# A change to a kernel

A Trainium2 kernel in raw Bass. Each change is traced through the code before it is run; then its result is given, and at the end why.

## The inputs

From the reference program:

~~~python
kernel_name = 'mk_perceiver_d2_seqx_r8_659c73'
~~~

The reference program's inputs, by name, type and shape:

~~~text
x: float32 [128, 32, 128]
ctx_1024: float32 [128, 257, 128]
L0_xattn_qkv_w: float32 [384, 128]
L0_xattn_kv_y_w: float32 [256, 128]
L0_xattn_proj_w: float32 [128, 128]
L0_xattn_proj_b: float32 [128]
L0_xattn_q_norm_w: float32 [8]
L0_xattn_k_norm_w: float32 [8]
L0_attn_Wq: float32 [128, 128]
L0_attn_bq: float32 [128]
L0_attn_Wk: float32 [128, 128]
L0_attn_bk: float32 [128]
L0_attn_Wv: float32 [128, 128]
L0_attn_bv: float32 [128]
L0_attn_Wp: float32 [128, 128]
L0_attn_bp: float32 [128]
L0_attn_lambda_q1: float32 [8, 1, 8]
L0_attn_lambda_k1: float32 [8, 1, 8]
L0_attn_lambda_q2: float32 [8, 1, 8]
L0_attn_lambda_k2: float32 [8, 1, 8]
L0_ffn_gate_w: float32 [64, 128]
L0_ffn_w_gate: float32 [64, 96, 128]
L0_ffn_w_up: float32 [64, 96, 128]
L0_ffn_w_down: float32 [64, 128, 96]
L1_xattn_W_qa: float32 [8, 128, 128]
L1_xattn_b_qa: float32 [8, 128]
L1_xattn_W_ka: float32 [8, 128, 128]
L1_xattn_b_ka: float32 [8, 128]
L1_xattn_W_va: float32 [8, 128, 128]
L1_xattn_b_va: float32 [8, 128]
L1_xattn_W_qt: float32 [8, 128, 128]
L1_xattn_b_qt: float32 [8, 128]
L1_xattn_W_kt: float32 [8, 128, 128]
L1_xattn_b_kt: float32 [8, 128]
L1_xattn_W_vt: float32 [8, 128, 128]
L1_xattn_b_vt: float32 [8, 128]
L1_xattn_W_o: float32 [8, 128, 128]
L1_xattn_b_o: float32 [8, 128]
L1_xattn_W_ffn: float32 [8, 128, 128]
L1_xattn_b_ffn: float32 [8, 128]
L1_xattn_gamma: float32 [8, 128]
L1_xattn_beta: float32 [8, 128]
L1_xattn_gating_factor: float32 [8]
L1_attn_Wq: float32 [128, 128]
L1_attn_bq: float32 [128]
L1_attn_Wk: float32 [128, 128]
L1_attn_bk: float32 [128]
L1_attn_Wv: float32 [128, 128]
L1_attn_bv: float32 [128]
L1_attn_Wo: float32 [128, 128]
L1_attn_bo: float32 [128]
L1_ffn_ln1_g: float32 [128]
L1_ffn_ln1_b: float32 [128]
L1_ffn_w_qkv: float32 [128, 384]
L1_ffn_b_qkv: float32 [384]
L1_ffn_w_o: float32 [128, 128]
L1_ffn_b_o: float32 [128]
L1_ffn_ln2_g: float32 [128]
L1_ffn_ln2_b: float32 [128]
L1_ffn_gate_w: float32 [128, 8]
L1_ffn_gate_b: float32 [8]
L1_ffn_W1: float32 [8, 128, 512]
L1_ffn_b1: float32 [8, 512]
L1_ffn_W2: float32 [8, 512, 128]
L1_ffn_b2: float32 [8, 128]
~~~

## The kernel

This version passes the check below. Parts that the changes do not touch are left out, as marked.

~~~python
import concourse.bass as bass
from concourse import mybir
from contextlib import ExitStack
from concourse.alu_op_type import AluOpType as ALU
FP32 = mybir.dt.float32
FP32R = mybir.dt.float32r
ACT = mybir.ActivationFunctionType
AX = mybir.AxisListType
P = 128
B, N, D = 128, 32, 128
M = 257
BT = P // N
TILES = B // BT
# ... lines 14 to 17 left out
SQUARES = ["x_q", "x_k", "x_v", "c_k", "c_v", "x_o",
# ... lines 19 to 21 left out
           "m_q", "m_k", "m_v", "m_o"]
COLS = ["x_qn", "x_kn", "a_bq", "a_bk",
        "y_bqa", "y_bqas", "y_bqt", "y_bqts", "y_bka", "y_bkas", "y_bkt", "y_bkts", "y_gamma", "y_beta",
# ... lines 25 to 31 stand in the diff
        if k == name:
            return at, w
        at += w
    raise KeyError(name)
def load_four(nc, eng, row, at, top):
    return nc.values_load_multi_w_load_instructions(row[:, at:at + 4], engines=(eng,), min_val=0, max_val=top,
                                                     skip_runtime_bounds_check_because="the table is clamped when it is made")[1]
class Signal:
    def __init__(self, sem, per=1, first=0):
        self.sem, self.per, self.first = sem, per, first
    def upto(self, tile, n=None):
        return tile * self.per + (self.per if n is None else n) + self.first
    def given(self, tile, n=None):
        value = self.upto(tile, n)
        return not isinstance(value, int) or value > 0
def bc(ap, shape):
    return ap.broadcast_to(list(shape))
def copy(pool, out, in_, one):
    for _ in in_.shape[2:]:
        one = one.unsqueeze(1)
    return pool.tensor_tensor(out, in_, bc(one, in_.shape), ALU.mult)
def signals(nc, prefix, names):
    out = {}
    for item in names.split():
        name, *more = item.split(":")
        out[name] = Signal(nc.alloc_semaphore(name=f"{prefix}_{name}"), *map(int, more))
    return out
def release(nc, *groups):
    nc.clear_and_free_semaphores([signal.sem for group in groups for signal in group])
    nc.all_engine_barrier()
# ... lines 62 to 70 left out
    act.activation(dst, log, ACT.Exp, scale=-0.5).then_inc(done.sem, 1)
def moments(dve, S, buf, slots, i, src, n="", after=None, each=True):
# ... lines 73 to 83 left out
    for s, t in slots:
        ins = dve.bn_aggr(mean[:, s, :], stats[:, s, :])
    ins.then_inc(S["mean" + n].sem, 1)
def normalize(dve, S, buf, slots, i, src, dst, n=""):
    _, mean, rstd = buf
# ... lines 89 to 92 left out
def self_attention(nc, sh, prefix, cfg):
    x, W, cols, rows = sh["x"], sh["W"], sh["cols"], sh["rows"]
# ... lines 95 to 100 left out
    GW = HG * (HD + 1)
# ... lines 102 to 108 left out
    S = signals(nc, prefix, "stats mean log rstd normed stats2 mean2 log2 rstd2 normed2 xT_turned xT qk_made q k "
                "kbd q_zeroed v_made vbd scored maxed shifted p inv p_turned pT mixed scaled biased o "
                "o_turned oT projected with_bias done:1:4")
    r = cfg.get("route")
    if r:
# ... lines 114 to 116 left out
        E, TOP, RK = r.E, r.TOP, P + r.E
    with ExitStack() as ctx:
        def sb(name, *shape):
            return ctx.enter_context(nc.sbuf_tensor(f"{prefix}_{name}", [P, SLOTS, *shape], FP32))
# ... lines 121 to 131 left out
        if r:
            def rb(name, *shape):
                return ctx.enter_context(nc.sbuf_tensor(f"{prefix}r_{name}", [P, SLOTS, *shape], FP32))
# ... lines 135 to 144 left out
        ps = ctx.enter_context(nc.psum_tensor(f"{prefix}_ps", [P, SLOTS, 2, WIDE], FP32))
        block = ctx.enter_context(nc.Block())
# ... lines 147 to 150 left out
        def run(eng, start, step, finish):
# ... lines 152 to 166 left out
            def _(sp):
                sp.dma_start(r.gate_w[:, :], r.gate_w_from).then_inc(R["gate_in"].sem, 16)
                if not r.first:
                    sp.dma_start(r.gate_b[:, :], r.gate_b_from.partition_broadcast(P)).then_inc(R["gate_in"].sem, 16)
# ... lines 171 to 212 left out
            def values(slots):
                for s, t in slots:
                    for b in range(BT):
                        for h in range(HG):
                            mm = pe.matmul(ps[h * N:(h + 1) * N, s, 0, b * D:(b + 1) * D],
                                           xT[:, s, b * N:(b + 1) * N], w("v"), start=True, stop=True)
                    mm.then_inc(S["v_made"].sem, 1)
# ... lines 220 to 428 left out
        def _(dve):
# ... lines 430 to 436 left out
            acc = sh["acc"]
# ... lines 438 to 449 left out
            def values(slots):
                for s, t in slots:
                    dve.wait_ge(S["v_made"].sem, S["v_made"].upto(t))
                    v = ps[:, s, 0, :].rearrange("p (b h d) -> p b h d", b=BT, h=H)
                    dve.tensor_tensor(vbd[:, s, :, :, 0:HD], v, bc(quad.unsqueeze(1).unsqueeze(3), (P, BT, H, HD)),
                                      ALU.mult).then_inc(S["vbd"].sem, 1)
# ... lines 456 to 460 left out
            def shift(slots):
# ... lines 462 to 500 left out
            def route_select(j):
                slots, mine, tiles = pair_of(j)
                dve.wait_ge(R["logits_made"].sem, R["logits_made"].upto(slots[-1][1]))
                for s, t in slots:
                    if r.first:
                        ins = dve.tensor_copy(logits[:, s, :], ps[:, s, 0, P:P + E])
                    else:
                        ins = dve.tensor_tensor(logits[:, s, :], ps[:, s, 0, P:P + E], r.gate_b[:, :], ALU.add)
# ... lines 509 to 516 left out
                for s, t in slots:
                    ins = dve.match_replace(marked[:, s, :], top[:, s, :], logits[:, s, :], LOWEST)
# ... lines 519 to 524 left out
            def route_base(j):
                slots, mine, tiles = pair_of(j)
                dve.wait_ge(R["ranked"].sem, R["ranked"].upto(slots[-1][1]))
                for s, t in slots:
                    ins = dve.tensor_tensor(r.bases[:, t, :], ps[:, s, 0, RK:RK + E], sh["region"][:, 0:E], ALU.add)
                ins.then_inc(R["based"].sem, 1)
            def route_rest(j):
# ... lines 532 to 538 left out
                for s, t in slots:
                    ins = dve.max(top8[:, s, :], val[:, s, :])
                ins.then_inc(R["found"].sem, 1)
                dve.wait_ge(R["found"].sem, R["found"].upto(j))
                dve.tensor_scalar(r.idx[:, tiles, :], top8[:, mine, :], -1.0, None, ALU.add).then_inc(R["slots"].sem, 1)
# ... lines 544 to 571 left out
                dve.tensor_reduce(r.share[:, tiles, :].unsqueeze(3), scaled[:, :, :, :], AX.X, ALU.add)\
                    .then_inc(R["share"].sem, 1)
                dve.wait_ge(R["share"].sem, R["share"].upto(j))
            def residual(slots):
                for s, t in slots:
                    dve.wait_ge(S["with_bias"].sem, S["with_bias"].upto(t))
                    dve.tensor_tensor(res[:, t, :], res[:, t, :], y1[:, s, :], ALU.add).then_inc(S["done"].sem, 1)
# ... lines 579 to 584 stand in the diff
                        dve.wait_ge(R["gate_in"].sem, R["gate_in"].upto(0))
                first, second = slots_of(0, 0), slots_of(1, 1)
                measure(0, first)
                norm(0, first)
                measure(1, second)
                values(first)
# ... lines 591 to 635 left out
def differential_weight(nc, dve, sh, lam):
    step = Signal(nc.alloc_semaphore(name="lambda_step"))
# ... lines 638 to 656 left out
def cross_attention_one(nc, sh, d):
    x, W, cols, rows = sh["x"], sh["W"], sh["cols"], sh["rows"]
    ident, quad, pick, batch, same8 = sh["ident"], sh["quad"], sh["pick"], sh["batch"], sh["same8"]
# ... lines 660 to 662 left out
    KEYS = M + N
    UN = 2 * BT
    GW = HG * HD
# ... lines 666 to 669 left out
    S = signals(nc, "x", f"k_made:{BT} k_squared:{BT} kss:{BT} k_log:{BT} k_root:{BT} k:{BT} v_made:{BT} v:{BT} "
                f"kx_in:{BT} scored:{UN} maxed:{UN} exped:{UN} kept:{UN} turned:{UN} pT:{UN} mixed:{UN} "
                "stats mean log rstd normed xT_turned xT qk_made qk_squared qk_kept qkss qk_log qk_root qn kn "
                "q_wide own_made vx vl px_turned pxT mixed_all inv maskinv last_scaled spread masked summed "
                "o_made o_parts oT projected with_bias done")
    ctx_in = [Signal(nc.alloc_semaphore(name=f"x_ctx_in{s}"), 16) for s in range(2)]
    with ExitStack() as ctx:
        def sb(name, *shape):
            return ctx.enter_context(nc.sbuf_tensor(f"x_{name}", [P, *shape], FP32))
# ... lines 679 to 698 left out
        block = ctx.enter_context(nc.Block())
        def run(eng, tile, start, finish):
# ... lines 701 to 710 left out
        def _(sp):
            def load(t, s):
                if S["v_made"].given(t - 2):
                    sp.wait_ge(S["v_made"].sem, S["v_made"].upto(t - 2))
                sp.dma_start(ctxT[:, s, :, :], d["ctx"][:, bass.ds(t * BT, BT), :]).then_inc(ctx_in[s].sem, 16)
            load(0, 0)
            load(1, 1)
            sh["load_later"](sp)
            with sp.Fori(1, TILES // 2) as i:
                load(i * 2, 0)
                load(i * 2 + 1, 1)
            sp.wait_ge(sh["later"].sem, sh["later"].upto(0))
# ... lines 723 to 725 left out
        def _(pe):
            def scores(t, s, u):
# ... lines 728 to 734 left out
                for g in range(2):
                    gg = 2 * p + g
# ... lines 737 to 790 left out
            def values(t, s, j):
                pe.wait_ge(S["k_log"].sem, S["k_log"].upto(t, j + 1))
                for c in range(MC):
                    mm = pe.matmul(ps_y[:, c * D:(c + 1) * D], ctxT[:, s, j, c * P:(c + 1) * P], w("c_v"),
                                   start=True, stop=True)
                mm.then_inc(S["v_made"].sem, 1)
# ... lines 797 to 1024 left out
                copy(pool, kT[:, j % 2, M:KEYS], kn[:, s, j * N:(j + 1) * N], sh["one"]).then_inc(S["kx_in"].sem, 1)
# ... lines 1026 to 1034 left out
                copy(pool, pl[:, s, 2 * p:2 * p + 2, b:b + 1], prob[:, p, :, ML:M], sh["one"]).then_inc(S["kept"].sem, 1)
# ... lines 1036 to 1233 left out
    x, W, cols, rows = sh["x"], sh["W"], sh["cols"], sh["rows"]
    ident, quad, pick, acc = sh["ident"], sh["quad"], sh["pick"], sh["acc"]
# ... lines 1236 to 1244 left out
    S = signals(nc, "y", f"ka_made:{BT} kt_made:{BT} ka_parts:{BT} kt_parts:{BT} ka:{BT} kt:{BT} v_made:{BT} v:{BT} "
                f"scored:{UN} maxed:{UN} exped:{UN} kept:{UN} turned:{UN} pT:{UN} mixed:{UN} "
                "stats mean log rstd normed z_kept xT_turned xT q_made q_parts qa qt wide_a wide_t last_made "
                "vl_biased vl pl_turned plT mixed_all inv maskinv masked o_made oT projected with_bias done "
                "last_zeroed last_kept row_masks:3 w_rounded ctx_rounded:4 ctx_split:4 rope_in gate_in gate_exped gate:4 "
                "weighed summed gathered")
    rows_in = [Signal(nc.alloc_semaphore(name=f"y_rows_in{s}"), 16 * TOP1) for s in range(2)]
    ctx_in = [Signal(nc.alloc_semaphore(name=f"y_ctx_in{s}"), 16) for s in range(2)]
    with ExitStack() as ctx:
        def sb(name, *shape, p=P, dt=FP32):
            return ctx.enter_context(nc.sbuf_tensor(f"y_{name}", [p, *shape], dt))
# ... lines 1256 to 1271 left out
        last, vlb, vl = sb("last", 2, KB), sb("vlb", D, p=KB), sb("vl", 2, BT, D, p=KB)
# ... lines 1273 to 1278 left out
        picked, weighed, summed = sb("picked", 2, TOP1 * D), sb("weighed", TOP1, D), sb("summed", D)
        idy, w8, ys = sh["idy"], sh["w8"], d["ys"]
# ... lines 1281 to 1285 left out
        block = ctx.enter_context(nc.Block())
# ... lines 1287 to 1297 left out
        def _(sp):
            def load(t, s):
                if S["v_made"].given(t - 2):
                    sp.wait_ge(S["v_made"].sem, S["v_made"].upto(t - 2))
                sp.dma_start(ctxT[:, s, :, :], d["ctx"][:, bass.ds(t * BT, BT), :]).then_inc(ctx_in[s].sem, 16)
            sp.dma_start(rope[:, :, :], d["rope"]).then_inc(S["rope_in"].sem, 16)
            sp.dma_start(gate[:, 0:1], d["gating"].partition_broadcast(P)).then_inc(S["gate_in"].sem, 16)
            load(0, 0)
            load(1, 1)
            with sp.Fori(1, TILES // 2) as i:
                load(i * 2, 0)
                load(i * 2 + 1, 1)
        def w_parts(first, last=None):
# ... lines 1311 to 1383 left out
            def values(t, s, j):
                pe.wait_ge(S["kt_parts"].sem, S["kt_parts"].upto(t, j + 1))
                for c in range(MC):
                    mm = products(pe, ps_x[:, c * 2 * D:(c + 1) * 2 * D], ctx_parts(s, j, c * P, (c + 1) * P),
                                  w_parts("y_va", "y_vt"))
                mm.then_inc(S["v_made"].sem, 1)
# ... lines 1390 to 1595 left out
                copy(pool, pl[:, s, p, :, b:b + 1], prob[:, p, :, ML:M], sh["one"]).then_inc(S["kept"].sem, 1)
# ... lines 1597 to 1635 left out
                copy(pool, acc[:, bass.ds(t, 1), :], xn[:, :].unsqueeze(1), sh["one"]).then_inc(S["z_kept"].sem, 1)
# ... lines 1637 to 1644 left out
                copy(pool, w_hi[:, :, :], W[:, SPLIT:SPLIT + NW, :], sh["one"]).then_inc(S["w_rounded"].sem, 1)
# ... lines 1646 to 1878 left out
def feed_forward(nc, sh):
    x, acc, W, cols, rows = sh["x"], sh["acc"], sh["W"], sh["cols"], sh["rows"]
    g, b = COLS.index("y_gamma"), COLS.index("y_beta")
    S = signals(nc, "z", "stats mean log rstd normed turned xT made biased relued done:1:8")
    with ExitStack() as ctx:
        def sb(name, *shape):
            return ctx.enter_context(nc.sbuf_tensor(f"z_{name}", [P, MANY, *shape], FP32))
        stats, mean, rstd, logv = sb("stats", 6), sb("mean", 2), sb("rstd", 1), sb("logv", 1)
        xn, xT, y1, y2 = sb("xn", D), sb("xT", D), sb("y1", D), sb("y2", D)
        ps = ctx.enter_context(nc.psum_tensor("z_ps", [P, MANY, WIDE], FP32))
        block = ctx.enter_context(nc.Block())
        @block.tensor
        def _(pe):
            with pe.Fori(0, TILES // MANY) as i:
                slots = [(s, i * MANY + s) for s in range(MANY)]
                for s, t in slots:
                    pe.wait_ge(S["normed"].sem, S["normed"].upto(t))
                    pe.transpose(ps[:, s, 0:P], xn[:, s, :], sh["ident"]).then_inc(S["turned"].sem, 1)
                for s, t in slots:
                    pe.wait_ge(S["xT"].sem, S["xT"].upto(t))
                    pe.matmul(ps[:, s, P:2 * P], xT[:, s, :], W[:, SQUARES.index("y_f"), :], start=True, stop=True)\
                        .then_inc(S["made"].sem, 1)
        @block.scalar
        def _(act):
            with act.Fori(0, TILES // MANY) as i:
                slots = [(s, i * MANY + s) for s in range(MANY)]
                inverse_root(act, S["mean"], S["log"], S["rstd"], i, mean[:, :, 1:2], logv[:, :, :],
                             rstd[:, :, :], 1.0, sh["eps_ln"])
                for s, t in slots:
                    act.wait_ge(S["turned"].sem, S["turned"].upto(t))
                    act.activation(xT[:, s, :], ps[:, s, 0:P], ACT.Identity, bias=cols[:, b:b + 1],
                                   scale=cols[:, g:g + 1]).then_inc(S["xT"].sem, 1)
                for s, t in slots:
                    act.wait_ge(S["biased"].sem, S["biased"].upto(t))
                    act.activation(y2[:, s, :], y1[:, s, :], ACT.Relu).then_inc(S["relued"].sem, 1)
        @block.gpsimd
        def _(pool):
            with pool.Fori(0, TILES // MANY) as i:
                for s in range(MANY):
                    t = i * MANY + s
                    pool.wait_ge(S["relued"].sem, S["relued"].upto(t))
                    pool.tensor_tensor(x[:, bass.ds(t, 1), :], x[:, bass.ds(t, 1), :], y2[:, s:s + 1, :], ALU.add)\
                        .then_inc(S["done"].sem, 1)
        @block.vector
        def _(dve):
            dve.sem_inc(S["done"].sem, MANY)
            with dve.Fori(0, TILES // MANY) as i:
                slots = [(s, i * MANY + s) for s in range(MANY)]
                moments(dve, S, (stats, mean, rstd), slots, i, lambda s, t: acc[:, t, :])
                normalize(dve, S, (stats, mean, rstd), slots, i, lambda s, t: acc[:, t, :], lambda s, t: xn[:, s, :])
                for s, t in slots:
                    dve.wait_ge(S["made"].sem, S["made"].upto(t))
                    dve.tensor_tensor(y1[:, s, :], ps[:, s, P:2 * P], rows[:, ROWS.index("y_bf"), :], ALU.add)\
                        .then_inc(S["biased"].sem, 1)
    release(nc, S.values())
E1, F1, TOP1 = 64, 96, 8
E2, F2, TOP2 = 8, 512, 2
GROUP = 4
GROUPS = TILES // GROUP
LOWEST = -3e38
REGION = B * N + P
BLOCK = P
BLOCKS, BLOCKS2 = 320, 72
PAIRS = BLOCKS // 2
STARTS = B * N // BLOCK
RING = 8
class Routing:
    def __init__(self, nc, ctx, sh, d, prefix, E, TOP, BLOCKS, LATE, xs, normed, gate_w, gate_b, share=None, idy=None, scale=None, bias=None):
        def sb(name, *shape, dt=FP32, p=P):
            return ctx.enter_context(nc.sbuf_tensor(f"{prefix}_{name}", [p, *shape], dt))
        BF = mybir.dt.bfloat16
        self.prefix, self.E, self.TOP, self.BLOCKS, self.LATE, self.xs = prefix, E, TOP, BLOCKS, LATE, xs
        self.first, self.scale, self.bias = scale is None, scale, bias
        self.gate_w_from, self.gate_b_from = gate_w, gate_b
        self.gate_w, self.gate_b = sb("gate_w", E), sb("gate_b", E)
        self.normed = sb("rows", TILES, D) if normed is None else normed
        self.idx = sb("idx", TILES, 8, dt=mybir.dt.uint32)
        self.idy = sb("idy", TILES, 8, dt=mybir.dt.uint32) if idy is None else idy
        self.share = sb("share", TILES, TOP) if share is None else share
        self.masks, self.bases = sb("masks", TILES, E, dt=BF), sb("bases", TILES, E)
        self.carry, self.carry_bf = sb("carry", E), sb("carry_bf", E, dt=BF)
# ... lines 1960 to 1966 stand in the diff
def place_blocks(nc, sh, r, load):
# ... lines 1968 to 1973 stand in the diff
            return ctx.enter_context(nc.sbuf_tensor(f"{prefix}_{name}", [p, *shape], dt))
        BF = mybir.dt.bfloat16
        cnt, cmp, nb, nb_bf = sb("cnt", 1, p=E), sb("cmp", STARTS, p=E), sb("nb", 1, p=E), sb("nb_bf", P, dt=BF, p=E)
        shift, vals, tops = sb("shift", E), sb("vals", TILES, E), sb("tops", TILES, 8)
        last, ind = sb("last", 1, p=E), sb("ind", BLOCKS, dt=BF, p=E)
        line = sb("line", 4, BLOCKS, p=1)
        tails, zeros = sb("tails", E, dt=mybir.dt.int32, p=1), sb("zeros", D)
        ps = ctx.enter_context(nc.psum_tensor(f"{prefix}_ps", [P, MANY, WIDE], FP32))
        block = ctx.enter_context(nc.Block())
        @block.tensor
        def _(pe):
            pe.matmul(ps[0:E, 0, 0:1], r.carry_bf[:, :], r.ones[:, 0:1], start=True, stop=True)
            pe.matmul(ps[0:1, 4, 0:E], r.ones[:, 0:1], r.carry_bf[:, :], start=True, stop=True)\
                .then_inc(S["counted"].sem, 1)
            pe.wait_ge(S["blocks"].sem, S["blocks"].upto(0))
            pe.matmul(ps[0:E, 1, 0:1], r.upper[0:E, 0:E], nb_bf[:, 0:1], start=True, stop=True)
            pe.matmul(ps[:, 5, 0:E], nb_bf[:, :], r.upper[0:E, 0:E], start=True, stop=True).then_inc(S["first"].sem, 1)
            pe.wait_ge(S["ends"].sem, S["ends"].upto(0))
            pe.matmul(ps[0:1, 2, 0:BLOCKS], r.ones[0:E, 0:1], ind[:, :], start=True, stop=True)
            pe.matmul(ps[0:1, 3, 0:BLOCKS], nb_bf[:, 0:1], ind[:, :], start=True, stop=True).then_inc(S["started"].sem, 1)
        @block.sync
# ... lines 1995 to 2004 stand in the diff
            pool.memset(zeros[:, :], 0.0).then_inc(S["zeros"].sem, 1)
# ... lines 2006 to 2011 stand in the diff
            dve.scalar_tensor_tensor(tails[:, :], ps[0:1, 4, 0:E], -1.0, sh["region"][0:1, 0:E], ALU.add, ALU.add)\
                .then_inc(S["tails"].sem, 1)
# ... lines 2014 to 2019 left out
            dve.tensor_copy(nb_bf[:, :], bc(nb[:, :], (E, P))).then_inc(S["blocks"].sem, 1)
            dve.wait_ge(S["first"].sem, S["first"].upto(0))
            dve.tensor_tensor(last[:, :], ps[0:E, 1, 0:1], nb[:, :], ALU.add).then_inc(step.sem, 1)
            dve.wait_ge(step.sem, step.upto(2))
            dve.tensor_scalar(ind[:, :], sh["blocks"][0:E, 0:BLOCKS], last[:, 0:1], None, ALU.is_ge).then_inc(S["ends"].sem, 1)
            dve.wait_ge(S["started"].sem, S["started"].upto(0))
            dve.tensor_scalar(line[:, 0, :], ps[0:1, 2, 0:BLOCKS], float(REGION), None, ALU.mult)
            dve.tensor_scalar(line[:, 1, :], ps[0:1, 2, 0:BLOCKS], float(E - 1), None, ALU.min)
            dve.tensor_scalar(line[:, 2, :], ps[0:1, 2, 0:BLOCKS], float(E), None, ALU.is_lt)
            dve.tensor_tensor(line[:, 3, :], sh["blocks"][0:1, 0:BLOCKS], ps[0:1, 3, 0:BLOCKS], ALU.subtract).then_inc(step.sem, 1)
            dve.wait_ge(step.sem, step.upto(3))
# ... lines 2031 to 2053 stand in the diff
            return ctx.enter_context(nc.sbuf_tensor(f"f_{name}", [p, *shape], dt))
        x, ident = sh["x"], sh["ident"]
        weights, tab = sb("weights", E1, 2 * F1 + D), r.tab
        xs, ys = d["xs"], d["ys"]
        held = Signal(nc.alloc_semaphore(name="f_weights_in"), 16)
        place_blocks(nc, sh, r, lambda sp: sp.dma_start(weights[:, :, :], d["w_one"]).then_inc(held.sem, 16))
        S = signals(nc, "fe", "xT_turned xT up_made silu hid h_turned hT down_made y_kept")
        x_in = [Signal(nc.alloc_semaphore(name=f"fe_x_in{s}"), 32) for s in range(RING)]
        y_out = [Signal(nc.alloc_semaphore(name=f"fe_y_out{s}"), 16) for s in range(RING)]
        with ExitStack() as inner:
            def sbi(name, *shape):
                return inner.enter_context(nc.sbuf_tensor(f"fe_{name}", [P, *shape], FP32))
            xg, yk = sbi("xg", RING, 2, D), sbi("yk", RING, 2, D)
# ... lines 2067 to 2076 left out
            def _(sp):
                at = {}
                def load(j):
                    s = j % RING
                    if j >= RING:
                        sp.wait_ge(S["xT_turned"].sem, S["xT_turned"].upto(j - RING))
                    if j % 2 == 0:
                        at[j], at[j + 1] = (lambda v: (v[0:2], v[2:4]))(
                            load_four(nc, mybir.EngineType.SP, tab[0:1, 0, :], 2 * j, E1 * REGION - BLOCK))
                    for c in range(2):
                        sp.dma_start(xg[:, s, c, :], xs[bass.ds(at[j][c], BLOCK), :]).then_inc(x_in[s].sem, 16)
                for j in range(PAIRS):
                    load(j)
# ... lines 2090 to 2124 left out
                        pe.wait_ge(S["y_kept"].sem, S["y_kept"].upto(j - 2))
# ... lines 2126 to 2142 left out
            def _(act):
# ... lines 2144 to 2156 left out
                def store(j):
                    s = j % RING
                    act.wait_ge(S["y_kept"].sem, S["y_kept"].upto(j))
                    act.dma_start(ys[j * 2 * BLOCK:(j + 1) * 2 * BLOCK, :].rearrange("(c p) d -> p c d", p=P),
                                  yk[:, s, :, :]).then_inc(y_out[s].sem, 16)
# ... lines 2162 to 2169 left out
                for s in range(RING):
                    act.wait_ge(y_out[s].sem, y_out[s].upto(PAIRS // RING - 1))
                act.preload_act_table_set("natural_log_exp_and_others")
            @block.vector
            def _(dve):
# ... lines 2175 to 2187 left out
                def keep_y(j):
                    b, s = j % 2, j % RING
                    dve.wait_ge(S["down_made"].sem, S["down_made"].upto(j))
                    if j >= RING:
                        dve.wait_ge(y_out[s].sem, y_out[s].upto(j // RING - 1))
                    dve.tensor_copy(yk[:, s, :, :], halves(ps_y, b, D)).then_inc(S["y_kept"].sem, 1)
# ... lines 2194 to 2198 left out
                    if j >= 0:
                        keep_y(j)
        release(nc, S.values(), x_in, y_out, [held])
# ... lines 2202 to 2212 stand in the diff
            sp.dma_start(w1[:, :, :], d["w1"]).then_inc(held.sem, 16)
            sp.dma_start(w2[:, :, :, :], d["w2"]).then_inc(held.sem, 16)
            sp.dma_start(b1[:, :, :], d["b1"].partition_broadcast(P)).then_inc(held.sem, 16)
            sp.dma_start(b2[:, :, :], d["b2"].partition_broadcast(P)).then_inc(held.sem, 16)
# ... lines 2217 to 2227 stand in the diff
            block = inner.enter_context(nc.Block())
            @block.sync
            def _(sp):
                for j in range(BLOCKS2):
                    s = j % RING
# ... lines 2233 to 2240 stand in the diff
                def find(j):
                    expert[j // 4] = load_four(nc, mybir.EngineType.PE, tab[0:1, 1, :], j, E2 - 1)
                def turn_x(j):
                    b, s = j % 2, j % RING
                    pe.wait_ge(x_in[s].sem, x_in[s].upto(j // RING))
# ... lines 2246 to 2263 left out
                def down(j):
                    b = j % 2
                    pe.wait_ge(S["hid"].sem, S["hid"].upto(j))
                    if j >= 2:
                        pe.wait_ge(S["y_kept"].sem, S["y_kept"].upto(j - 2))
# ... lines 2269 to 2272 left out
                pe.wait_ge(held.sem, held.upto(0))
# ... lines 2274 to 2285 left out
            def _(act):
                g, b_ = COLS.index("m_g2"), COLS.index("m_b2")
                def keep_xT(j):
# ... lines 2289 to 2292 left out
                    act.activation(xT[:, b, :], ps_x[:, b, 0:P], ACT.Identity, bias=cols[:, b_:b_ + 1],
                                   scale=cols[:, g:g + 1]).then_inc(S["xT"].sem, 1)
                def relu(j):
                    b = j % 2
                    act.wait_ge(S["h_turned"].sem, S["h_turned"].upto(j))
                    if j >= 2:
# ... lines 2299 to 2321 stand in the diff
                def keep_up(j):
                    b = j % 2
                    if j % 4 == 0:
                        expert[j // 4] = load_four(nc, mybir.EngineType.DVE, tab[0:1, 1, :], j, E2 - 1)
# ... lines 2326 to 2331 left out
                def keep_y(j):
                    b, s = j % 2, j % RING
                    dve.wait_ge(S["down_made"].sem, S["down_made"].upto(j))
                    if j >= RING:
                        dve.wait_ge(y_out[s].sem, y_out[s].upto(j // RING - 1))
                    dve.tensor_tensor(yk[:, s:s + 1, :], ps_y[:, b:b + 1, 0:D], b2[:, bass.ds(expert[j // 4][j % 4], 1), :], ALU.add)\
                        .then_inc(S["y_kept"].sem, 1)
                dve.wait_ge(held.sem, held.upto(0))
                for j in range(-2, BLOCKS2):
                    if j + 2 < BLOCKS2:
# ... lines 2342 to 2382 stand in the diff
B_CFG = dict(q="b_q", k="b_k", v="b_v", o="b_o", bq="b_bq", bk="b_bk", bv="b_bv", bo="b_bo")
M_CFG = dict(q="m_q", k="m_k", v="m_v", o="m_o", bq="m_bq", bk="m_bk", bv="m_bv", bo="m_bo",
             norm_g="m_g1", norm_b="m_b1", twice=True)
def perceiver(nc, d, out, phases="xafybme"):
    with ExitStack() as ctx:
        def sb(name, shape):
            return ctx.enter_context(nc.sbuf_tensor(name, shape, FP32))
        sh = {}
        x = sb("x", [P, TILES, D])
        W = sb("W", [P, len(SQUARES), D])
        cols = sb("cols", [P, len(COLS)])
        rows = sb("rows", [P, len(ROWS), D])
        consts = sb("consts", [P, sum(CONSTS.values())])
        lam_in, lam_prod, lam_sum = sb("lam_in", [P, 256]), sb("lam_prod", [P, 128]), sb("lam_sum", [P, 32])
        sh.update(x=x, W=W, cols=cols, rows=rows, lam_in=lam_in[:, :], lam_prod=lam_prod[:, :],
                  lam_sum=lam_sum[:, :], acc=sb("acc", [P, TILES, D]), w8=sb("w8", [P, TILES, TOP1]),
                  idy=ctx.enter_context(nc.sbuf_tensor("idy", [P, TILES, TOP1], mybir.dt.uint32)))
        sh["lambda_capped"] = Signal(nc.alloc_semaphore(name="lambda_capped"))
        sh["lambda_exped"] = Signal(nc.alloc_semaphore(name="lambda_exped"))
        for k in CONSTS:
            at, n = const_offset(k)
# ... lines 2404 to 2406 left out
        loaded = nc.alloc_semaphore(name="loaded")
        first = SQUARES.index("x_o") + 1
        later = Signal(nc.alloc_semaphore(name="later_loaded"), 48)
        def load_later(sp):
            sp.dma_start(W[:, first:, :], d["squares"][:, first:, :]).then_inc(later.sem, 16)
            sp.dma_start(rows[:, 1:, :], d["rows"][1:, :].partition_broadcast(P)).then_inc(later.sem, 16)
            sp.dma_start(lam_in[:, :], d["lam"].partition_broadcast(P)).then_inc(later.sem, 16)
        sh.update(load_later=load_later, later=later)
        with nc.Block() as block:
            @block.sync
            def _(sp):
                sp.dma_start(x[:, :, :], d["x"].rearrange("(t p) d -> p t d", p=P)).then_inc(loaded, 16)
                sp.dma_start(W[:, 0:first, :], d["squares"][:, 0:first, :]).then_inc(loaded, 16)
                sp.dma_start(cols[:, :], d["cols"]).then_inc(loaded, 16)
                sp.dma_start(consts[:, :], d["consts"]).then_inc(loaded, 16)
                sp.dma_start(rows[:, 0:1, :], d["rows"][0:1, :].partition_broadcast(P)).then_inc(loaded, 16)
                sp.wait_ge(loaded, 80)
            @block.vector
            def _(dve):
                dve.memset(eps[:, 0:1], LN_EPS)
                dve.memset(eps[:, 1:2], RMS_EPS)
            @block.scalar
            def _(act):
                act.preload_act_table_set("natural_log_exp_and_others")
        if "x" in phases:
            cross_attention_one(nc, sh, d)
        with ExitStack() as routed:
            r = Routing(nc, routed, sh, d, "f", E1, TOP1, BLOCKS, 3, d["xs"], sh["acc"], d["gate_one"], None,
                        share=sh["w8"], idy=sh["idy"])
# ... lines 2436 to 2442 left out
        with ExitStack() as routed:
            g, b = COLS.index("m_g2"), COLS.index("m_b2")
            r = Routing(nc, routed, sh, d, "g", E2, TOP2, BLOCKS2, 1, d["xs2"], None, d["gate_two"], d["gate_b"],
                        scale=cols[:, g:g + 1], bias=cols[:, b:b + 1])
# ... lines 2447 to 2450 left out
def _constants():
    import numpy as np
    p = np.arange(P)
    c = {
# ... lines 2455 to 2461 left out
        "own4s": (p[:, None] // 8 % 4 == np.arange(4)[None, :]) * 8.0 ** -0.5,
        "quad": p[:, None] // N == np.arange(16)[None, :] % 4,
        "pick": p[:, None] % N == np.arange(N)[None, :],
        "one": np.ones((P, 1)),
        "upper": p[:, None] < p[None, :],
        "region": np.tile(np.arange(E1) * REGION + 1, (P, 1)),
# ... lines 2468 to 2473 stand in the diff
    inv = 1.0 / 10000.0 ** (np.arange(0, hd, 2, dtype=np.float32) / np.float32(hd))
    angle = np.arange(M, dtype=np.float32)[None, :] * inv.astype(np.float32)[p % hd % 8][:, None]
    sign = np.where(p % 2 == 0, -1.0, 1.0)[:, None]
    rope = np.stack([np.cos(angle), np.sin(angle) * sign], axis=1).astype(np.float32)
    return np.concatenate([c[k].astype(np.float32) for k in CONSTS], axis=1), rope
def _layout(i):
# ... lines 2480 to 2522 left out
    return {k: np.ascontiguousarray(v) for k, v in a.items()}
def kernel(**inputs):
    import concourse.bacc as _bacc
    from concourse.bass_utils import run_bass_kernel_spmd as _run
    nc = _bacc.Bacc("TRN2", target_bir_lowering=False, num_devices=1)
    arrays = _layout(inputs)
# ... lines 2529 to 2536 stand in the diff
    r = _run(nc, [{k + "_dram": v for k, v in arrays.items()}], core_ids=[0])
    return r.results[0]["out"].reshape(B, N, D)
~~~

## The check

Each version is built for the chip and then run in the instruction-level simulator with its race detector on. The run must end, and the outputs must be finite and agree with the reference within bounds. A version can fail by a data race, a semaphore race, a deadlock, NaN or inf, wrong values, a read of memory that it has not written, or a refusal by the build. The simulator fills memory that was never written with NaN and refuses most reads of bytes that still belong to an earlier tile.

## Change 1, to the kernel above

~~~diff
--- before.py
+++ after.py
@@ -25,7 +25,8 @@
         "b_bq", "b_bk", "m_bq", "m_bk", "m_g1", "m_b1", "m_g2", "m_b2"]
 ROWS = ["x_bo", "a_bv", "a_bo", "y_bva", "y_bvt", "y_bo", "y_bf", "b_bv", "b_bo", "m_bv", "m_bo"]
 CONSTS = {"ident": 128, "same8": 128, "head8": 16, "head16": 8, "head8s": 16, "head16q": 4, "quad": 16, "own4": 4, "own4s": 4,
-          "pick": 32, "batch": 4, "iota": 8, "one": 1, "upper": 128, "region": 64, "starts": 32, "blocks": 320}
+          "pick": 32, "batch": 4, "iota": 8, "one": 1, "upper": 128, "region": 64, "starts": 32, "blocks": 320,
+          "dest": 64, "dump": 16}
 def const_offset(name):
     at = 0
     for k, w in CONSTS.items():
@@ -579,6 +580,9 @@
             def start():
                 if r:
                     dve.tensor_copy(r.upper[:, :], sh["upper"])
+                    if not r.first:
+                        dve.tensor_copy(r.dest[:, :, :].rearrange("p t k -> p (t k)"), sh["dest"])
+                        dve.tensor_copy(r.dump[:, :], sh["dump"])
                     dve.memset(r.ones[:, :], 1.0).then_inc(R["ready"].sem, 1)
                     dve.tensor_scalar(own_bias[:, :], own4, col("bk"), None, ALU.mult).then_inc(R["own_bias"].sem, 1)
                     if not r.first:
@@ -1960,7 +1964,16 @@
         self.upper, self.ones = sb("upper", P, dt=BF), sb("ones", P, dt=BF)
         self.tab = sb("tab", 2, BLOCKS, dt=mybir.dt.int32, p=1)
         self.scattered = Signal(nc.alloc_semaphore(name=f"{prefix}_scattered"), 16)
+        self.named = None if self.first else Signal(nc.alloc_semaphore(name=f"{prefix}_named"), 16)
+        if not self.first:
+            self.xs_to = d["xs2_to"]
+            self.dest = sb("dest", TILES, TOP, dt=mybir.dt.uint32)
+            self.dump = sb("dump", 2 * E, dt=mybir.dt.uint32)
     def scatter(self, pool, t):
+        if not self.first:
+            for k in range(self.TOP):
+                pool.indirect_dma_start(out=self.xs_to, out_offset=bass.IndirectOffsetOnAxis(ap=self.idx[:, t, k:k + 1], axis=0),
+                                        in_=self.dest[:, t, k:k + 1], in_offset=None).then_inc(self.named.sem, 16)
         for k in range(self.TOP):
             pool.indirect_dma_start(out=self.xs, out_offset=bass.IndirectOffsetOnAxis(ap=self.idx[:, t, k:k + 1], axis=0),
                                     in_=self.normed[:, t, :], in_offset=None).then_inc(self.scattered.sem, 16)
@@ -1968,6 +1981,7 @@
     prefix, E, TOP, BLOCKS, xs, tab, idy = r.prefix, r.E, r.TOP, r.BLOCKS, r.xs, r.tab, r.idy
     S = signals(nc, prefix, "zeros tails counted cmp blocks first ends started table")
     zeroed = Signal(nc.alloc_semaphore(name=f"{prefix}_zeroed"), 16)
+    dumped = Signal(nc.alloc_semaphore(name=f"{prefix}_dumped"), 16)
     step = Signal(nc.alloc_semaphore(name=f"{prefix}_step"))
     with ExitStack() as ctx:
         def sb(name, *shape, dt=FP32, p=P):
@@ -1995,10 +2009,19 @@
         def _(sp):
             load(sp)
             sp.wait_ge(S["zeros"].sem, S["zeros"].upto(0))
+            if not r.first:
+                spare, spare_to = xs[E * REGION:, :], r.xs_to[E * REGION:, :]
+                sp.dma_start(spare.rearrange("(u p) d -> p u d", p=P), bc(zeros[:, :].unsqueeze(1), (P, E, D)))\
+                    .then_inc(dumped.sem, 16)
+                sp.dma_start(spare_to.rearrange("(u p) o -> p (u o)", p=P), r.dump[:, E:2 * E]).then_inc(dumped.sem, 16)
             sp.wait_ge(S["tails"].sem, S["tails"].upto(0))
             for e in range(E):
                 at = sp.value_load(tails[0:1, e:e + 1], min_val=e * REGION, max_val=e * REGION + B * N)
                 sp.dma_start(xs[bass.ds(at, BLOCK), :], zeros[:, :]).then_inc(zeroed.sem, 16)
+                if not r.first:
+                    sp.dma_start(r.xs_to[bass.ds(at, BLOCK), :], r.dump[:, e:e + 1]).then_inc(dumped.sem, 16)
+            if not r.first:
+                sp.wait_ge(dumped.sem, dumped.upto(E + 1))
             sp.wait_ge(zeroed.sem, zeroed.upto(E - 1))
         @block.gpsimd
         def _(pool):
@@ -2006,6 +2029,8 @@
             for t in range(TILES - 2 * r.LATE, TILES):
                 r.scatter(pool, t)
             pool.wait_ge(r.scattered.sem, r.scattered.upto(TILES * TOP - 1))
+            if not r.first:
+                pool.wait_ge(r.named.sem, r.named.upto(TILES * TOP - 1))
         @block.vector
         def _(dve):
             dve.wait_ge(S["counted"].sem, S["counted"].upto(0))
@@ -2031,23 +2056,28 @@
             dve.scalar_tensor_tensor(line[:, 0, :], line[:, 3, :], float(BLOCK), line[:, 0, :], ALU.mult, ALU.add)\
                 .then_inc(step.sem, 1)
             dve.wait_ge(step.sem, step.upto(4))
-            dve.tensor_tensor(tab[:, 0, :], line[:, 0, :], line[:, 2, :], ALU.mult)
-            dve.tensor_copy(tab[:, 1, :], line[:, 1, :])
-            dve.scalar_tensor_tensor(shift[:, :], ps[:, 5, 0:E], float(BLOCK), sh["region"][:, 0:E], ALU.mult, ALU.subtract)\
-                .then_inc(step.sem, 1)
-            dve.wait_ge(step.sem, step.upto(5))
-            dve.tensor_tensor(vals[:, :, :], r.bases[:, :, :], bc(shift[:, :].unsqueeze(1), (P, TILES, E)), ALU.add)\
-                .then_inc(step.sem, 1)
-            dve.wait_ge(step.sem, step.upto(6))
-            dve.tensor_tensor(vals[:, :, :], vals[:, :, :], r.masks[:, :, :], ALU.mult).then_inc(step.sem, 1)
-            dve.wait_ge(step.sem, step.upto(7))
-            for t in range(TILES):
-                ins = dve.max(tops[:, t, :], vals[:, t, :])
-            ins.then_inc(step.sem, 1)
-            dve.wait_ge(step.sem, step.upto(8))
-            dve.tensor_copy(idy[:, :, :], tops[:, :, :]).then_inc(S["table"].sem, 1)
-            dve.wait_ge(S["table"].sem, S["table"].upto(0))
-    release(nc, S.values(), [r.scattered, zeroed, step])
+            if not r.first:
+                dve.tensor_copy(tab[:, 0, :], line[:, 0, :])
+                dve.tensor_copy(tab[:, 1, :], line[:, 1, :]).then_inc(S["table"].sem, 1)
+                dve.wait_ge(S["table"].sem, S["table"].upto(0))
+            else:
+                dve.tensor_tensor(tab[:, 0, :], line[:, 0, :], line[:, 2, :], ALU.mult)
+                dve.tensor_copy(tab[:, 1, :], line[:, 1, :])
+                dve.scalar_tensor_tensor(shift[:, :], ps[:, 5, 0:E], float(BLOCK), sh["region"][:, 0:E], ALU.mult, ALU.subtract)\
+                    .then_inc(step.sem, 1)
+                dve.wait_ge(step.sem, step.upto(5))
+                dve.tensor_tensor(vals[:, :, :], r.bases[:, :, :], bc(shift[:, :].unsqueeze(1), (P, TILES, E)), ALU.add)\
+                    .then_inc(step.sem, 1)
+                dve.wait_ge(step.sem, step.upto(6))
+                dve.tensor_tensor(vals[:, :, :], vals[:, :, :], r.masks[:, :, :], ALU.mult).then_inc(step.sem, 1)
+                dve.wait_ge(step.sem, step.upto(7))
+                for t in range(TILES):
+                    ins = dve.max(tops[:, t, :], vals[:, t, :])
+                ins.then_inc(step.sem, 1)
+                dve.wait_ge(step.sem, step.upto(8))
+                dve.tensor_copy(idy[:, :, :], tops[:, :, :]).then_inc(S["table"].sem, 1)
+                dve.wait_ge(S["table"].sem, S["table"].upto(0))
+    release(nc, S.values(), [r.scattered, zeroed, dumped, step], [] if r.first else [r.named])
 def experts_one(nc, sh, d, r):
     with ExitStack() as ctx:
         def sb(name, *shape, dt=FP32, p=P):
@@ -2202,11 +2232,11 @@
 def experts_two(nc, sh, d, out, r):
     K = F2 // P
     x, acc, ident, cols = sh["x"], sh["acc"], sh["ident"], sh["cols"]
-    xs, ys = d["xs2"], d["ys2"]
+    xs, xs_to, chosen = d["xs2"], d["xs2_to"], d["chosen"]
     with ExitStack() as ctx:
         def sb(name, *shape, dt=FP32, p=P):
             return ctx.enter_context(nc.sbuf_tensor(f"g_{name}", [p, *shape], dt))
-        share, idy, tab = r.share, r.idy, r.tab
+        share, tab = r.share, r.tab
         w1, w2, b1, b2 = sb("w1", E2, F2), sb("w2", E2, K, D), sb("b1", E2, F2), sb("b2", E2, D)
         held = Signal(nc.alloc_semaphore(name="g_weights_in"), 64)
         def load(sp):
@@ -2217,11 +2247,13 @@
         place_blocks(nc, sh, r, load)
         S = signals(nc, "ge", "xT_turned xT up_made up_kept h_turned hid down_made y_kept")
         x_in = [Signal(nc.alloc_semaphore(name=f"ge_x_in{s}"), 16) for s in range(RING)]
+        to_in = [Signal(nc.alloc_semaphore(name=f"ge_to_in{s}"), 16) for s in range(2 * RING)]
         y_out = [Signal(nc.alloc_semaphore(name=f"ge_y_out{s}"), 16) for s in range(RING)]
         with ExitStack() as inner:
             def sbi(name, *shape):
                 return inner.enter_context(nc.sbuf_tensor(f"ge_{name}", [P, *shape], FP32))
             xg, yk = sbi("xg", RING, D), sbi("yk", RING, D)
+            to = inner.enter_context(nc.sbuf_tensor("ge_to", [P, 2 * RING], mybir.dt.uint32))
             xT, up_s, hid = sbi("xT", 2, P), sbi("up", 2, K, P), sbi("hid", 2, K, P)
             ps_x, ps_u, ps_h, ps_y = (inner.enter_context(nc.psum_tensor(f"ge_ps_{n}", [P, 2, WIDE], FP32))
                                       for n in ("x", "u", "h", "y"))
@@ -2233,8 +2265,12 @@
                     if j >= RING:
                         sp.wait_ge(S["xT_turned"].sem, S["xT_turned"].upto(j - RING))
                     if j % 4 == 0:
-                        at = load_four(nc, mybir.EngineType.SP, tab[0:1, 0, :], j, E2 * REGION - BLOCK)
+                        at = load_four(nc, mybir.EngineType.SP, tab[0:1, 0, :], j, E2 * REGION + (E2 - 1) * BLOCK)
                     sp.dma_start(xg[:, s, :], xs[bass.ds(at[j % 4], BLOCK), :]).then_inc(x_in[s].sem, 16)
+                    w = j % (2 * RING)
+                    if j >= 2 * RING:
+                        sp.wait_ge(y_out[s].sem, y_out[s].upto(j // RING - 2))
+                    sp.dma_start(to[:, w:w + 1], xs_to[bass.ds(at[j % 4], BLOCK), :]).then_inc(to_in[w].sem, 16)
             @block.tensor
             def _(pe):
                 expert = {}
@@ -2299,23 +2335,22 @@
                         act.wait_ge(S["down_made"].sem, S["down_made"].upto(j - 2))
                     act.activation(hid[:, b, :, :], ps_h[:, b, :].rearrange("p (k n) -> p k n", k=K), ACT.Relu)\
                         .then_inc(S["hid"].sem, 1)
-                def store(j):
-                    s = j % RING
-                    act.wait_ge(S["y_kept"].sem, S["y_kept"].upto(j))
-                    act.dma_start(ys[j * BLOCK:(j + 1) * BLOCK, :], yk[:, s, :]).then_inc(y_out[s].sem, 16)
                 for j in range(-3, BLOCKS2):
                     if j + 3 < BLOCKS2:
                         keep_xT(j + 3)
                     if 0 <= j + 1 < BLOCKS2:
                         relu(j + 1)
-                    if j >= 1:
-                        store(j - 1)
-                store(BLOCKS2 - 1)
-                for s in range(RING):
-                    act.wait_ge(y_out[s].sem, y_out[s].upto(BLOCKS2 // RING - 1))
             @block.gpsimd
             def _(pool):
                 pool.tensor_tensor(acc[:, :, :], acc[:, :, :], x[:, :, :], ALU.add)
+                for j in range(BLOCKS2):
+                    s, w = j % RING, j % (2 * RING)
+                    pool.wait_ge(to_in[w].sem, to_in[w].upto(j // (2 * RING)))
+                    pool.wait_ge(S["y_kept"].sem, S["y_kept"].upto(j))
+                    pool.indirect_dma_start(out=chosen, out_offset=bass.IndirectOffsetOnAxis(ap=to[:, w:w + 1], axis=0),
+                                            in_=yk[:, s, :], in_offset=None).then_inc(y_out[s].sem, 16)
+                for s in range(RING):
+                    pool.wait_ge(y_out[s].sem, y_out[s].upto(BLOCKS2 // RING - 1))
             @block.vector
             def _(dve):
                 expert = {}
@@ -2342,41 +2377,49 @@
                         keep_up(j + 2)
                     if j >= 0:
                         keep_y(j)
-        release(nc, S.values(), x_in, y_out, [held])
-        S = signals(nc, "gg", "halved added")
-        SLOT, RUN = 8, 4
-        rows_in = [Signal(nc.alloc_semaphore(name=f"gg_rows_in{s}"), 16 * TOP2) for s in range(SLOT)]
+        release(nc, S.values(), x_in, to_in, y_out, [held])
+        S = signals(nc, "gg", "first second added")
+        RUN = 4
+        picked = sb("picked", TOP2, TILES, D)
+        rows_in = [Signal(nc.alloc_semaphore(name=f"gg_rows_in{n}"), 16 * TOP2) for n in range(TILES // RUN)]
         stored = Signal(nc.alloc_semaphore(name="gg_stored"), 16)
-        picked = sb("picked", SLOT, TOP2, D)
         with nc.Block() as block:
+            @block.sync
+            def _(sp):
+                for n in range(TILES // RUN):
+                    run = slice(n * RUN, (n + 1) * RUN)
+                    for k in range(TOP2):
+                        rows = chosen[k * B * N:(k + 1) * B * N, :].rearrange("(p t) d -> p t d", t=TILES)
+                        sp.dma_start(picked[:, k, run, :], rows[:, run, :]).then_inc(rows_in[n].sem, 16)
+                table = out.rearrange("(t p) d -> p t d", p=P)
+                for n in range(TILES // RUN):
+                    run = slice(n * RUN, (n + 1) * RUN)
+                    sp.wait_ge(S["added"].sem, S["added"].upto(n))
+                    sp.dma_start(table[:, run, :], acc[:, run, :]).then_inc(stored.sem, 16)
+                sp.wait_ge(stored.sem, stored.upto(TILES // RUN - 1))
+            @block.scalar
+            def _(act):
+                for n in range(TILES // RUN):
+                    act.wait_ge(rows_in[n].sem, rows_in[n].upto(0))
+                    for t in range(n * RUN, (n + 1) * RUN):
+                        ins = act.activation(picked[:, 0, t, :], picked[:, 0, t, :], ACT.Identity, scale=share[:, t, 0:1])
+                    ins.then_inc(S["first"].sem, 1)
+            @block.vector
+            def _(dve):
+                for n in range(TILES // RUN):
+                    dve.wait_ge(rows_in[n].sem, rows_in[n].upto(0))
+                    for t in range(n * RUN, (n + 1) * RUN):
+                        ins = dve.scalar_tensor_tensor(acc[:, t, :], picked[:, 1, t, :], share[:, t, 1:2], acc[:, t, :],
+                                                       ALU.mult, ALU.add)
+                    ins.then_inc(S["second"].sem, 1)
             @block.gpsimd
             def _(pool):
-                for t in range(TILES):
-                    s = t % SLOT
-                    if t >= SLOT:
-                        pool.wait_ge(S["added"].sem, S["added"].upto(t - SLOT))
-                    for k in range(TOP2):
-                        pool.indirect_dma_start(out=picked[:, s, k, :], out_offset=None, in_=ys,
-                                                in_offset=bass.IndirectOffsetOnAxis(ap=idy[:, t, k:k + 1], axis=0))\
-                            .then_inc(rows_in[s].sem, 16)
-            @block.vector
-            def _(dve):
-                for t in range(TILES):
-                    s = t % SLOT
-                    dve.wait_ge(rows_in[s].sem, rows_in[s].upto(t // SLOT))
-                    dve.scalar_tensor_tensor(acc[:, t, :], picked[:, s, 0, :], share[:, t, 0:1], acc[:, t, :], ALU.mult,
-                                             ALU.add).then_inc(S["halved"].sem, 1)
-                    dve.wait_ge(S["halved"].sem, S["halved"].upto(t))
-                    dve.scalar_tensor_tensor(acc[:, t, :], picked[:, s, 1, :], share[:, t, 1:2], acc[:, t, :], ALU.mult,
-                                             ALU.add).then_inc(S["added"].sem, 1)
-            @block.sync
-            def _(sp):
-                table = out.rearrange("(t p) d -> p t d", p=P)
                 for n in range(TILES // RUN):
-                    sp.wait_ge(S["added"].sem, S["added"].upto((n + 1) * RUN - 1))
-                    sp.dma_start(table[:, n * RUN:(n + 1) * RUN, :], acc[:, n * RUN:(n + 1) * RUN, :])\
-                        .then_inc(stored.sem, 16)
-                sp.wait_ge(stored.sem, stored.upto(TILES // RUN - 1))
+                    run = slice(n * RUN, (n + 1) * RUN)
+                    pool.wait_ge(S["first"].sem, S["first"].upto(n))
+                    pool.wait_ge(S["second"].sem, S["second"].upto(n))
+                    pool.tensor_tensor(acc[:, run, :], acc[:, run, :], picked[:, 0, run, :], ALU.add)\
+                        .then_inc(S["added"].sem, 1)
     release(nc, S.values(), rows_in, [stored])
 A_CFG = dict(q="a_q", k="a_k", v="a_v", o="a_o", bq="a_bq", bk="a_bk", bv="a_bv", bo="a_bo")
 A_CFG["lambda"] = True
@@ -2468,6 +2511,9 @@
         "starts": np.tile(np.arange(STARTS) * BLOCK, (P, 1)),
         "blocks": np.tile(np.arange(BLOCKS), (P, 1)),
         "iota": np.tile(np.arange(E2), (P, 1)),
+        "dest": np.tile(np.arange(TOP2) * B * N, TILES)[None, :] + np.repeat(np.arange(TILES), TOP2)[None, :]
+        + p[:, None] * TILES,
+        "dump": TOP2 * B * N + np.arange(2 * E2)[None, :] * P + p[:, None],
         "batch": p[:, None] // N == np.arange(BT)[None, :],
     }
     hd = 16
@@ -2529,8 +2575,9 @@
     d = {k: nc.dram_tensor(k + "_dram", v.shape, mybir.dt.from_np(v.dtype), kind="ExternalInput").ap()
          for k, v in arrays.items()}
     d["xs"] = nc.dram_tensor("f_xs", (E1 * REGION, D), FP32, kind="Internal").ap()
-    d["xs2"] = nc.dram_tensor("g_xs", (E2 * REGION, D), FP32, kind="Internal").ap()
-    d["ys2"] = nc.dram_tensor("g_ys", (BLOCKS2 * BLOCK, D), FP32, kind="Internal").ap()
+    d["xs2"] = nc.dram_tensor("g_xs", (E2 * REGION + E2 * BLOCK, D), FP32, kind="Internal").ap()
+    d["xs2_to"] = nc.dram_tensor("g_xs_to", (E2 * REGION + E2 * BLOCK, 1), mybir.dt.uint32, kind="Internal").ap()
+    d["chosen"] = nc.dram_tensor("g_chosen", (TOP2 * B * N + 2 * E2 * P, D), FP32, kind="Internal").ap()
     d["ys"] = nc.dram_tensor("f_ys", (BLOCKS * BLOCK, D), FP32, kind="Internal").ap()
     out = nc.dram_tensor("out", (B * N, D), FP32, kind="ExternalOutput").ap()
     perceiver(nc, d, out)
~~~

### Trace

1. Diff in order.
 - `CONSTS` gains `dest` (64) and `dump` (16).
 - `start()` copies them into uint32 `r.dest` and `r.dump`.
 - `Routing` gains `named`, `xs_to`, `dest`, `dump`; `scatter` adds two indirect DMAs per tile into `xs_to`.
 - `place_blocks` gains `dumped`, spare fills, and tail writes to `xs_to`. Pool waits on `named`. The second routing's table drops the mask multiply and `idy`.
 - `experts_two` adds `to` [128,16] and `to_in` (16 semaphores). Pool scatters `yk` into `chosen`, and the ACT stores go.
 - The combine loads `picked` [128,2,32,128] and splits work over ACT, DVE and Pool.
 - DRAM: `xs2` grows, `xs2_to` and `chosen` are new, `ys2` goes.

2. Constants. TILES = 32, B*N = 4096, REGION = 4224, E2 = 8. `dest[p,t,k]` = 4096k + 32p + t, with maximum 4096 + 4064 + 31 = 8191. `dump[p,u]` = 8192 + 128u + p, with maximum 8192 + 1920 + 127 = 10239. `chosen` has 8192 + 2048 = 10240 rows, so every index is inside. All values are exact in fp32, and widths 64 = 32·2 and 16 = 2·8 match the tiles.

3. Who writes `r.dest` before the scatters read it? DVE does, in `start()`, ahead of the memset that increments `R["ready"]`. The scatter reads `idx`, whose increment `R["slots"]` comes much later on DVE. The Trainium skill gives VectorE a strict FIFO queue, and Pool's existing need for `idx` puts it behind a later DVE completion. The exact Pool wait line is left out.

4. Scatter counts. Each of 32 tiles gives 2 `named` increments of 16: 1024. `named.upto(TILES * TOP - 1)` = 63·16 + 16 = 1024. Only the full total is waited for in the printed code, so completion order among these DMAs does not matter. Operand `self.dest[:, t, k:k+1]` is [128,1] uint32 into rows of one uint32, so there is no cast.

5. Fills. `xs[E*REGION:]` is 34816 − 33792 = 1024 rows = 8·128, against a source of (128, 8, 128). The `xs_to` spare is [128,8] against `r.dump[:, 8:16]`. Is the destination of stride 128 legal? The skill says a strided last dim lowers to one descriptor per element, slow but allowed: 1024 descriptors, 64 per engine, far below 65,535. Grouping `(u o)` joins a dim of size one, which leaves a single stride of 128; how the builder's rearrange treats that is not printed.

6. `dumped` count: two spare DMAs plus eight tails = 10, 160 in value. `dumped.upto(E + 1)` = 9·16 + 16 = 160. `zeros` is waited for before its first DMA. In the first routing `dumped` is never raised, only cleared.

7. Do tails collide with the late scatters? The tail of expert e starts at e·4224 + count and covers 128 rows; scattered indices stay below the count. With count 4096 the end is (e+1)·4224, inside the region. The byte ranges are disjoint, so no order is needed.

8. Table without the mask. For block j past all experts, `line[:, 0]` = 8·4224 + (j − total)·128. Total is at least 8192/128 = 64, so j − total ≤ 71 − 64 = 7, with address at most 33792 + 896 = 34688. That equals the new `load_four` maximum `E2 * REGION + (E2 - 1) * BLOCK`, and +128 gives exactly 34816. The sum of ceilings is at most 71, so 72 blocks cover all. `line[:, 1]` is still capped at 7.
 DVE's read of `line` follows `step.upto(4)`. The copy of row 1 increments `table`, behind the copy of row 0 in the same queue. Matmul bank 5 is written but no longer read.

9. Duplicate or unwritten targets? A partial last block reads fewer than 128 rows past the count, all covered by the tail fill with `dump[:, e]`. Spare blocks use columns 8 to 15, once each. Real rows carry unique `dest` values, so every `chosen` index occurs at most once, and all rows 0..8191 are written since each token scatters both k. Expert 7 on zero rows gives finite results into dump rows nobody reads.

10. `to` ring. j=0: w=0, no wait. j=16: w=0, s=0, waits `y_out[0].upto(0)` = 16, the scatter of block 0. j=40: w=8, s=0, `upto(3)` = 64, blocks 0, 8, 16, 24; 24 is the previous owner of w=8. j=71: w=7, s=7, `upto(6)` = 112, block 55. All match.
 Pool waits `to_in[w].upto(j // 16)`: j=0 gives 16, j=71 gives 80, the fifth use. Each `to_in` has at most one DMA in flight.

11. `yk` ring. The removed ACT store carried the `y_kept` wait and the final `y_out` waits; Pool now has both. DVE waits `y_out[s].upto(j // RING - 1)` before overwriting. Could SP's wait be met by a mixture? The next increment to `y_out[s]` needs `y_kept` of j+8, which needs DVE to have seen the previous full count. The final `upto(8)` = 144 = 9·16.

12. Cycle? SP at j needs blocks j−8 turned and j−16 scattered. Pool at j needs `to_in(j)` and `y_kept(j)`; DVE at j needs scatter j−8. Every dependence listed here points to an earlier block or to an earlier stage of the same block. No loop forms.

13. Combine. `rows_in` is 2 DMAs of 16 and per is 32, so `upto(0)` = 32. `chosen` viewed `(p t) d` with t=32 makes row 32p + t land at [p, t], as in `dest`. Does slot k still pair with `share[:, t, k]`? The old `idy` came from `dve.max` over masked bases, highest expert first. `idx` comes from `dve.max` over `val`, whose formation is left out; the printed base adds `region`, so region order gives the same descending expert order.

14. ACT scales plane 0 in place while DVE uses plane 1 and `acc`: disjoint bytes. Pool waits `first` and `second` at n+1, then adds into `acc`; SP stores after `added`. Last-instruction increments cover four FIFO instructions on ACT or DVE. Pool's add reads no bytes of a preceding Pool instruction in that block. The earlier Pool write of `acc` lies behind `release`'s barrier. All operands are SBUF fp32, legal for their engines.

15. Space: `picked` is 32 KiB per partition against 8 before, but `xg`, `yk` and the other inner buffers are closed by then. w1, w2, b1, b2 are 52 KiB, `x` and `acc` 32, the routing near 20. The full total has left-out parts, though the visible sum is far under 208 KiB. The persistent extra constants are 320 bytes, in phases whose totals are not printed.

16. Weighing: no printed fault remains. The riskiest new access is reading rows 0..8191 of `chosen` after data-driven scatters; Pool's final `y_out[s].upto(BLOCKS2 // RING - 1)` and the barrier close it, and the unique `dest`/`dump` values keep its rows written once. Residual risk lies in the strided spare DMA at build time and in unprinted space. The forecast is a pass.

Verdict before the run: it passes the check (chance of passing: 79 in 100).

### Result

The version was refused by the build.

~~~text
ValueError: Your last dimension for g_xs_to ap.ap=[[1, 128], [128, 8]] isn't contiguous! This results in O(n) DMAs for 1 element each. Fix or silence with `dma_start(..., allow_slow_non_contiguous=True)` or `with nc.allow_non_contiguous_dma(reason=...)`, which add [1, 1] padding
  line 2491, in perceiver: experts_two(nc, sh, d, out, r)
  line 2247, in experts_two: place_blocks(nc, sh, r, load)
  line 2008, in place_blocks: @block.sync
  line 2016, in _: sp.dma_start(spare_to.rearrange("(u p) o -> p (u o)", p=P), r.dump[:, E:2 * E]).then_inc(dumped.sem, 16)
~~~

## Trying a fix

Step 5 found this fault and judged it allowed: the spare fill of `xs_to`. In the message's `[[1, 128], [128, 8]]`, the first pair is `p` and the last is `(u o)` with step 128, so the build refuses it for `g_xs_to`. A repair needs unit step last. Spare rows need distinct dump values, in any order.

~~~diff
--- before.py
+++ after.py
@@ -2014,5 +2014,5 @@
                 sp.dma_start(spare.rearrange("(u p) d -> p u d", p=P), bc(zeros[:, :].unsqueeze(1), (P, E, D)))\
                     .then_inc(dumped.sem, 16)
-                sp.dma_start(spare_to.rearrange("(u p) o -> p (u o)", p=P), r.dump[:, E:2 * E]).then_inc(dumped.sem, 16)
+                sp.dma_start(spare_to.rearrange("(p u) o -> p (u o)", p=P), r.dump[:, E:2 * E]).then_inc(dumped.sem, 16)
             sp.wait_ge(S["tails"].sem, S["tails"].upto(0))
             for e in range(E):
~~~

The destination becomes [[8, 128], [1, 8]], contiguous last, with the same 1024 elements. Spare row 8p + u now holds 8192 + 128(8 + u) + p, a rearrangement of the same distinct values, so no scatter into `chosen` repeats an index. `dumped` still reaches 160 and no space is added. The tail writes and `to` loads cover consecutive one-element rows of `xs_to`. What stopped at the build was never simulated, so a hidden race or space refusal remains the main risk; a pass is likelier. Chance of passing: 77 in 100.

The patched version passed the check.

The run confirms that this pattern was the only obstacle to the check; the patched version was not run on a chip. The patch cures the fault for the check: the innermost step really becomes 1, with no allowance flag. A unit step last was not the only possible repair: the message offers an explicit allowance. It adds no DMA, wait or order, and gives up only the order of the distinct dump numbers in the spare rows, so each spare block now mixes columns 8 to 15. No other printed DMA needs the same mend.

## Why change 1 failed

The rule comes from the build: in raw Bass the last dimension of a DMA's access pattern must be contiguous, unless slow access is allowed explicitly. The Trainium skill's DMA page explains the cost, one descriptor per element, and advises a rearrangement that makes the last dimension contiguous. Before the change `xs_to` did not exist, and the printed rearranged DRAM views kept `d` innermost.

On a chip. The build refuses this version, so no program exists and nothing reaches a chip.

The trace in hindsight. Step 5 reached the right line and saw the stride, but "slow but allowed" had no support: the skill's row gives the cost and tells the author to rearrange. The count of 1024 descriptors, 64 per engine, answered the 65,535 limit, which is a different rule.

The step also turned its doubt to whether `(u o)` could be grouped; the grouping went through. Step 16 repeated this DMA as a residual build risk but still forecast a pass.

The choice of order was free. Step 9 needs each dump number to occur once, not at a given spare row, so `(p u)` serves as well as `(u p)` and matches the contiguous columns of `r.dump`. The neighbouring `xs` fill keeps `d` innermost and the tail writes cover consecutive one-element rows of `xs_to`, so of the fills only this DMA had the shape.

The counts in steps 4, 6, 10 and 11 hold for the patched version too: 1024 for `named`, 160 for `dumped`, 112 and 144 for `y_out`.

To carry over. When a DMA uses a rearranged or sliced DRAM view, write out its [step, count] pairs and check that the last one with a count above 1 has step 1. A small descriptor count does not excuse a strided last dimension, because in raw Bass the builder refuses it unless slow access is explicitly allowed. Where the rows only need distinct values, choose the grouping that keeps the last dimension contiguous.
